# A change to a kernel

A Trainium2 kernel in raw Bass. Each change is traced through the code before it is run; then its result is given, and at the end why.

## The inputs

From the reference program:

~~~python
kernel_name = 'mk_decoder_preln_d1_seqx_r4_1f12a7'
~~~

The reference program's inputs, by name, type and shape:

~~~text
x: float32 [4, 1024, 256]
ctx_1024: float32 [4, 77, 256]
itok_BxS_1_4095: int32 [4, 1024]
L0_attn_in_proj_w: float32 [1024, 256]
L0_attn_conv_w: float32 [512, 1, 4]
L0_attn_x_proj_w: float32 [96, 512]
L0_attn_dt_proj_w: float32 [512, 64]
L0_attn_dt_proj_b: float32 [512]
L0_attn_A_log: float32 [512, 16]
L0_attn_D: float32 [512]
L0_attn_out_proj_w: float32 [256, 512]
L0_xattn_Wq: float32 [256, 256]
L0_xattn_bq: float32 [256]
L0_xattn_Wk: float32 [256, 256]
L0_xattn_bk: float32 [256]
L0_xattn_Wv: float32 [256, 256]
L0_xattn_bv: float32 [256]
L0_xattn_Wo: float32 [256, 256]
L0_xattn_bo: float32 [256]
L0_ffn_gate_w: float32 [8, 256]
L0_ffn_gate_up_w: float32 [8, 2048, 256]
L0_ffn_down_w: float32 [8, 256, 1024]
~~~

## The kernel

This version passes the check below. Parts that the changes do not touch are left out, as marked.

~~~python
import numpy as np
import concourse.bass as bass
from concourse import mybir
from collections import namedtuple
from contextlib import ExitStack
F32, BF16, I32, U32 = mybir.dt.float32, mybir.dt.bfloat16, mybir.dt.int32, mybir.dt.uint32
ACT = mybir.ActivationFunctionType
ALU = mybir.AluOpType
AXX = mybir.AxisListType.X
P = 128
BANK = 512
EPS = 1e-5
# ... lines 13 to 84 left out
def mamba_phase(nc, place, ident, x, in_w, conv_w, xproj_w, dtproj_w, dtproj_b, a_log, d_vec, out_w, ident_c, c_rows_dram, x1, attention):
    NB, T, DM = x.shape
# ... lines 87 to 91 left out
    CT = BANK
    TI = CT // P
    HALVES = T // CT
    NCH = NB * HALVES
# ... lines 96 to 105 left out
    with ExitStack() as ctx:
# ... lines 107 to 204 left out
        def _(sp):
# ... lines 206 to 217 left out
            def c_rows(h):
                return c_rows_dram[(h + 1) // HALVES, :, ((h + 1) % HALVES) * CT:((h + 1) % HALVES + 1) * CT]
# ... lines 220 to 257 left out
        def _(pool):
# ... lines 259 to 264 left out
            def tail_sums(c):
                n = 5 * (c // HALVES)
# ... lines 267 to 279 left out
            def pair(k):
# ... lines 281 to 285 left out
                if c % HALVES == 0 and e + 2 == KE:
# ... lines 287 to 291 left out
            def slot(h, s, at, has_p, has_s, has_e):
# ... lines 293 to 298 left out
                if has_p:
# ... lines 300 to 304 left out
                    if s == 0 and c % HALVES:
                        tail_sums(c)
                    if s == SILU_AT and c % HALVES:
                        pool.wait_ge(tail_step, 5 * (c // HALVES) + 5)
# ... lines 309 to 319 left out
        def _(act):
# ... lines 321 to 349 left out
            def slot(h, s, at, has_p, has_s, has_e):
# ... lines 351 to 383 left out
                if s == SILU_AT and (has_p or has_s):
                    if c and has_p:
                        if c % HALVES:
                            act.wait_ge(tail_added, c // HALVES + 1)
# ... lines 388 to 424 left out
        def _(dve):
            v = nc.vector
            def scan(k):
# ... lines 428 to 431 left out
                if k >= 2 * KE:
                    dve.wait_ge(hc_done, (k - 2 * KE) // 2 + 1)
                    gone = row - 2
                    if e == 0 and gone // N % HALVES == 0:
                        dve.wait_ge(carried, gone // (N * HALVES) * N + gone % N + 1)
                initial = carry[:, n, e:e + 1] if c % HALVES else 0.0
                if c % HALVES and e == 0:
                    dve.wait_ge(carried, c // HALVES * N + n + 1)
                v.tensor_tensor_scan(h_ring[:, n % 2, e, :], a_ring[:, k % A_RING, :], ps[:, BX + k % 2, :], initial,
                                     ALU.mult, ALU.add).then_inc(scan_done, 1)
            def conv(c, e, k):
                done = TAIL * (KE * c + e)
                src, tap = bank("IN", c, e), TAIL - k
                if k == 0:
# ... lines 446 to 449 left out
                    if c % HALVES == 0:
# ... lines 451 to 645 left out
def attention_parts(nc, place, weights, sem, ident, ps, x1, ctx_t, pos, wq, wk, wv, wo, bq, bk, bv, bo, head_mask_c, v_mask_c,
                    inv_freq_c, gate_w, rank_c, route_c, rec_c, blank_c, steps_c, x2, xn2, spare, slots, tables):
    NBR, T, DM = x1.shape
# ... lines 649 to 654 left out
    NC = NBR * T // CH
# ... lines 656 to 658 left out
    UNITS = v_mask_c.shape[1]
    ROWS = [min(P, HP * M - g * P) for g in range(UNITS)]
    REP = 3
    assert (UNITS - 1) * P % M + P <= REP * M and M - 1 + P <= REP * M
# ... lines 663 to 672 left out
    HALVES = 2 * NC
# ... lines 674 to 686 left out
    k_blk, v_all = place("t_k_blk", [P, KD, NBR, HP * M]), place("t_v_all", [P, NBR, UNITS, DM])
    v_mask = place("t_v_mask", [P, UNITS, HP])
# ... lines 689 to 691 left out
    mv1, mv2 = place("t_mv1", [P, TI, 2]), place("t_mv2", [P, TI, 2])
    rstd1, rstd2 = place("t_rstd1", [P, TI]), place("t_rstd2", [P, TI])
    nmr2 = place("t_nmr2", [P, TI])
# ... lines 695 to 722 left out
    ln2, log2, rstd2_ready, xn2_ready = sem("t_ln2"), sem("t_log2"), sem("t_rstd2_ready"), sem("t_xn2_ready")
    nmr2_ready = sem("t_nmr2_ready")
# ... lines 725 to 730 left out
    tr_done, tr_evac, pv_done, o_evac = sem("t_tr_done"), sem("t_tr_evac"), sem("t_pv_done"), sem("t_o_evac")
# ... lines 732 to 736 left out
    V_FILLS = NBR * UNITS // 2
# ... lines 738 to 746 left out
    C5, C6, C7 = NC - 3, NC - 2, NC - 1
# ... lines 748 to 754 left out
    def units(g):
        half, at = g // TI, g % TI
        found = [(half - 2, 4)] if at == 0 else [(half - 1, 0), (half - 1, 1)] if at == 1 else [(half - 1, at)]
        return [(h, u) for h, u in found if 0 <= h < HALVES]
    def products(g):
# ... lines 760 to 762 left out
        return [(h, u) for h, u in found if 0 <= h < HALVES]
# ... lines 764 to 775 left out
    LATE_NT_BANK = {C6: (S_BANK + 3, S_BANK + 2), C7: (S_BANK + 2, S_BANK + 3)}
    LATE_LG_BANK = {C6: J_BANK, C7: S_BANK + 1}
    RK_BANK = {C6: T_BANK, C7: T_BANK + 1}
    def rank_bank(c):
        return ps[:, RK_BANK.get(c, J_BANK), :]
    def o_bank(h):
        return ps[:, LATE_O_BANK if h == HALVES - 1 else O_BANK, :]
# ... lines 783 to 837 left out
    def pool_program(pool):
        tt = nc.gpsimd.tensor_tensor
        def mask_value(b, u):
            pool.wait_ge(v_evac, (b * UNITS + u) // 2 + 1)
# ... lines 842 to 844 left out
        def mask_values(b):
            for u in range(UNITS):
# ... lines 847 to 880 left out
        def drain():
# ... lines 882 to 884 left out
            for c in (C5, C6, C7):
                for n in range(2 * TI):
                    scatter(c, n)
        def slot(g):
# ... lines 889 to 897 left out
                normalise(g - 1)
            if 0 <= c + 1 < NC:
                for k in range(ROPE):
                    if q == ROPE_AT[k]:
                        rope(c + 1, k)
            if 0 <= c < NC and q == 1:
                pool.wait_ge(xn_ready, TI * c + TI)
                tt(xa[c % X_RING][:], xa[c % X_RING][:], bo_bc[:].unsqueeze(1).to_broadcast([P, TI, DM]),
                   ALU.add).then_inc(bo_added, 1)
            if c >= 0 and c % CB == CB - 1 and c // CB + 1 < NBR and q in MASK_AT:
                for u in range(UNITS):
                    if q == MASK_AT[u]:
                        mask_value(c // CB + 1, u)
            for n in range(2 * TI):
                k = chunk_at(g, SCATTER_AT + n)
                if k is not None:
                    scatter(k, n)
        return slot
    def act_program(act):
        a = nc.scalar
        def root(rstd, chain, log, c, ready):
            act.wait_ge(chain, LN * c + LN)
            a.activation(rstd[:], rstd[:], ACT.Ln).then_inc(log, 1)
            act.wait_ge(log, c + 1)
            a.activation(rstd[:], rstd[:], ACT.Exp, scale=-0.5).then_inc(ready, 1)
        def apply(c, out, nmr, rstd, nmr_ready, ready):
            act.wait_ge(nmr_ready, c + 1)
            for i in range(TI):
                a.activation(out[:, i, :], xa[c % X_RING][:, i, :], ACT.Identity, bias=nmr[:, i:i + 1],
                             scale=rstd[:, i:i + 1]).then_inc(ready, 1)
        def exps(g):
            act.wait_ge(max_done, g + 1)
            half = g // TI
            if half >= P_RING and g % TI == 0:
                act.wait_ge(tr_done, UNITS * (half - P_RING) + UNITS)
            src, dst = scores_of(g), probs_of(g)
            for h in range(HP):
                last = a.activation(dst[:, h, :], src[:, h // (HP // 2), h % (HP // 2), :], ACT.Exp,
                                    bias=nmax[:, g % 2, h:h + 1])
            last.then_inc(exp_done, 1)
        def turned(h, u):
            k, n = UNITS * h + u, ROWS[u]
            act.wait_ge(tr_done, k + 1)
            if k >= T_RING:
                act.wait_ge(pv_done, k - T_RING + 1)
            a.activation(pT[0:n, k % T_RING, :], ps[0:n, T_BANK + k % 2, :], ACT.Copy).then_inc(tr_evac, 1)
        def head_out(h):
            act.wait_ge(pv_done, UNITS * h + UNITS)
            if h >= 4 and h % 2 == 0:
                act.wait_ge(out_done, 2 * (h // 2 - 1))
            a.activation(oT[:, h // 2 % 2, h % 2, :], o_bank(h), ACT.Copy).then_inc(o_evac, 1)
        def keys_and_angles():
            act.wait_ge(k_consts, N_K)
            for c in range(KD):
                act.wait_ge(k_done, c + 1)
                a.activation(kT[:, c, :], ps[:, O_BANK, 0:NBR * M], ACT.Identity,
                             bias=bk_col[:, c:c + 1]).then_inc(k_evac, 1)
            act.wait_ge(trig_step, 8)
            a.activation(sin_t[:], ang[:], ACT.Sin).then_inc(sin_done, 1)
            act.wait_ge(trig_step, 10)
            a.activation(cos_t[:], tmp_t[:], ACT.Sin).then_inc(sin_done, 1)
            a.preload_act_table_set(EXP_LN)
        def gap_root(c):
            act.wait_ge(gap_ready, c + 1)
            a.activation(gap[:, c % 2, :], gap[:, c % 2, :], ACT.Exp).then_inc(gap_exp, 1)
        def normed(c):
            if c >= 2:
                act.wait_ge(xn2_kept, 16 * (c - 1))
                act.wait_ge(nt_done, KD * (c - 1))
            apply(c, xn2s[:, c % 2, :, :], nmr2, rstd2, nmr2_ready, xn2_ready)
        def norm_turned(c, i):
            act.wait_ge(nt_done, KD * c + i + 1)
            if i == 0:
                act.wait_ge(lg_done, c)
            a.activation(xn2T[:, i, :], ps[:, LATE_NT_BANK[c][i], :], ACT.Copy).then_inc(late_nt, 1)
        def drain():
            L = HALVES - 1
            turned(L - 1, 4)
            head_out(L - 1)
            turned(L, 0)
# ... lines 978 to 990 stand in the diff
            gap_root(C6)
            norm_turned(C7, 1)
            gap_root(C7)
        def slot(g):
            if g == TOTAL:
                return drain()
            c, q = g // HT, g % HT
            if g == START + 1:
                keys_and_angles()
            if g % TI == 2 and 0 <= g // TI - 2 < HALVES:
                head_out(g // TI - 2)
            if 0 <= g < TOTAL:
                exps(g)
            for h, u in units(g):
                turned(h, u)
            for kind, k, i in jobs(g):
                if kind == "XT":
                    act.wait_ge(xt_done, KD * k + i + 1)
                    if i == 0 and k:
                        act.wait_ge(q_done, 2 * k)
                    a.activation(xnT[:, i, :], job_bank, ACT.Copy).then_inc(emptied, 1)
                if kind == "QT":
                    act.wait_ge(qt_done, KD * k + i + 1)
                    if k >= 2:
                        act.wait_ge(s_done, HT * (k - 2) + HT)
                    a.activation(qT[:, k % 2, i, :], job_bank, ACT.Copy, scale=SCALE).then_inc(emptied, 1)
                if kind == "NT":
                    act.wait_ge(nt_done, KD * k + i + 1)
                    if i == 0 and k:
                        act.wait_ge(lg_done, k)
                    a.activation(xn2T[:, i, :], job_bank, ACT.Copy).then_inc(emptied, 1)
            k = chunk_at(g, GAP_AT)
            if k is not None:
                gap_root(k)
            if q == 0 and 0 <= c - 2 < NC:
                root(rstd2, ln2, log2, c - 2, rstd2_ready)
            if q == 1 and 0 <= c - 2 < NC:
                normed(c - 2)
            if q == 6 and 0 <= c + 2 < NC:
                root(rstd1, ln1, log1, c + 2, rstd1_ready)
        return slot
    def dve_program(dve):
        v = nc.vector
        def step(ins, n):
            ins.then_inc(trig_step, 1)
            dve.wait_ge(trig_step, n)
        def angles():
            dve.wait_ge(angle_consts, N_ANGLE)
            step(v.tensor_copy(pos_f[:], pos_i[:]), 1)
            step(v.tensor_tensor(ang[:], pos_f[:].unsqueeze(2).to_broadcast([P, NC * TI, HD // 2]),
                                 inv_freq[:].unsqueeze(1).to_broadcast([P, NC * TI, HD // 2]), ALU.mult), 2)
            step(v.tensor_scalar(turns[:], ang[:], 1 / TWO_PI, ROUND, ALU.mult, ALU.add), 3)
            step(v.tensor_scalar(turns[:], turns[:], ROUND, None, ALU.subtract), 4)
            for n, part in enumerate((C1, C2, C3)):
                step(v.scalar_tensor_tensor(out=ang[:], in0=turns[:], scalar=-part, in1=ang[:],
                                            op0=ALU.mult, op1=ALU.add), 5 + n)
            step(v.tensor_scalar(ang[:], ang[:], PI_IN, -PI_IN, ALU.min, ALU.max), 8)
            step(v.scalar_tensor_tensor(out=tmp_t[:], in0=ang[:], scalar=-1.0, in1=ang[:],
                                        op0=ALU.mult, op1=ALU.min), 9)
            step(v.tensor_scalar(tmp_t[:], tmp_t[:], np.pi / 2, None, ALU.add), 10)
        def key_blocks():
            dve.wait_ge(k_consts, N_K)
            for c in range(KD):
                dve.wait_ge(k_evac, c + 1)
                for h in range(HP):
                    v.tensor_scalar(k_blk[:, c, :, h * M:(h + 1) * M], kT[:, c, :].rearrange("p (b m) -> p b m", m=M),
                                    mask[:, h:h + 1], None, ALU.mult).then_inc(k_blocks, 1)
        def values(f):
            dve.wait_ge(v_done, f + 1)
            v.tensor_tensor(v_all[:].rearrange("p b g d -> p (b g) d")[:, 2 * f:2 * f + 2, :],
                            ps[:, O_BANK, :].rearrange("p (i d) -> p i d", d=DM),
                            bv_bc[:].unsqueeze(1).to_broadcast([P, 2, DM]), ALU.add).then_inc(v_evac, 1)
        def measure(c, i, st, chain):
            v.bn_stats(st[:, i, :], xa[c % X_RING][:, i, :]).then_inc(chain, 1)
        def spread(c, st, mv, rstd, chain):
            for i in range(TI):
                dve.wait_ge(chain, LN * c + i + 1)
                v.bn_aggr(mv[:, i, :], st[:, i, :]).then_inc(chain, 1)
            dve.wait_ge(chain, LN * c + 2 * TI)
            v.tensor_scalar(rstd[:], mv[:, :, 1], EPS, None, ALU.add).then_inc(chain, 1)
        def apply(c, out, mv, rstd, rstd_ready, ready):
            dve.wait_ge(rstd_ready, c + 1)
            for i in range(TI):
                v.tensor_scalar(out[:, i, :], xa[c % X_RING][:, i, :], mv[:, i, 0:1], rstd[:, i:i + 1],
                                ALU.subtract, ALU.mult).then_inc(ready, 1)
        def shift(c, out, mv, rstd, rstd_ready, ready):
            dve.wait_ge(rstd_ready, c + 1)
            v.scalar_tensor_tensor(out=out[:], in0=mv[:, :, 0], scalar=-1.0, in1=rstd[:],
                                   op0=ALU.mult, op1=ALU.mult).then_inc(ready, 1)
# ... lines 1080 to 1105 left out
        def choose(c, part):
            k = part // 2
            if part == 0:
                if c < C6:
                    wait_emptied(dve, "LG", c)
                else:
                    dve.wait_ge(late_lg, c - C6 + 1)
            if part % 2 == 0:
                then(v.reduce_max(best[:, k, :], by_token(lg[:]), AXX))
                then(v.tensor_tensor(cand[:], lg[:], over_e(best[:, k, :]), ALU.is_equal))
                then(v.scalar_tensor_tensor(out=cand[:], in0=cand[:], scalar=-float(E), in1=over_i(index_past),
                                            op0=ALU.mult, op1=ALU.add))
            else:
                then(v.tensor_reduce(pick[:, k, :], by_token(cand[:]), AXX, ALU.min))
                then(v.tensor_tensor(one[:, k, :, :], over_i(index), over_e(pick[:, k, :]), ALU.is_equal))
            if part == 1:
                then(v.scalar_tensor_tensor(out=lg[:], in0=one[:, 0, :, :], scalar=-3.0e38, in1=lg[:],
                                            op0=ALU.mult, op1=ALU.add))
            if part == 3:
                then(v.tensor_tensor(both[:], one[:, 0, :, :], one[:, 1, :, :], ALU.add))
                v.tensor_tensor_scan(upto[:].rearrange("p e i -> p (e i)"), segment,
                                     both[:].rearrange("p e i -> p (e i)"), 0.0, ALU.mult, ALU.add).then_inc(chosen, 1)
                v.tensor_tensor(gap[:, c % 2, :], best[:, 1, :], best[:, 0, :], ALU.subtract).then_inc(gap_ready, 1)
        def share_out(c):
            dve.wait_ge(gap_exp, c + 1)
            e = gap[:, c % 2, :]
            then(v.tensor_scalar(share[:], e, 1.0, None, ALU.add))
            then(v.reciprocal(share[:], share[:]))
            v.tensor_copy(rec[:, c * TI:(c + 1) * TI, 0, 1], share[:])
            v.tensor_tensor(rec[:, c * TI:(c + 1) * TI, 1, 1], e, share[:], ALU.mult)
        def place(c):
            dve.wait_ge(rk_done, c + 1)
            v.tensor_tensor(base[:, c % 2, :], rank_bank(c)[:, E * TI:E * TI + E],
                            base[:, (c + 1) % 2, :] if c else index_cap, ALU.add)
            then(v.tensor_tensor(where[:], rank_bank(c)[:, 0:E * TI].rearrange("p (e i) -> p e i", e=E),
                                 over_i(base[:, (c + 1) % 2, :] if c else index_cap), ALU.add))
            then(v.tensor_tensor(at[:], one[:], where[:].unsqueeze(1).to_broadcast([P, 2, E, TI]), ALU.mult))
            if c <= C5:
                v.sem_inc(emptied, 1)
            then(v.reduce_sum(pos_f32[:], at[:].rearrange("p k e i -> p k i e"), AXX))
            if c >= 2:
                dve.wait_ge(scattered[c % 2], 16 * 2 * TI * (c // 2))
            v.tensor_copy(pos_u[:, c % 2, :, :], pos_f32[:]).then_inc(placed, 1)
        def list_steps():
            last = base[0:1, (NC + 1) % 2, :]
            then(v.scalar_tensor_tensor(out=count_i[:], in0=route[0:1, 2 * E:3 * E], scalar=-1.0, in1=last,
                                        op0=ALU.mult, op1=ALU.add))
            then(v.tensor_scalar(count_i[:], count_i[:], P - 1, None, ALU.add))
            then(v.tensor_scalar(tiles_i[:], count_i[:], 7, None, ALU.arith_shift_right))
            then(v.tensor_scalar(pairs_i[:], count_i[:], 8, None, ALU.arith_shift_right))
            then(v.tensor_copy(tiles[:], tiles_i[:]))
            then(v.tensor_copy(pairs[:], pairs_i[:]))
            ones = route[0:1, 3 * E + 1:3 * E + 2].to_broadcast([1, E])
            then(v.tensor_tensor_scan(pend[:], ones, pairs[:], 0.0, ALU.mult, ALU.add))
            then(v.tensor_tensor(pstart[:], pend[:], pairs[:], ALU.subtract))
            then(v.tensor_scalar(pstart[:], pstart[:], float(PAIRS), None, ALU.min))
            then(v.tensor_scalar(pend[:], pend[:], float(PAIRS), None, ALU.min))
            then(v.memset(full[:, E:E + 1], 0.0))
            then(v.tensor_tensor(full[:, 0:E], pend[:], pstart[:], ALU.subtract))
            then(v.scalar_tensor_tensor(out=tiles[:], in0=full[:, 0:E], scalar=-2.0, in1=tiles[:],
                                        op0=ALU.mult, op1=ALU.add))
            then(v.tensor_tensor_scan(send[:], ones, tiles[:], 0.0, ALU.mult, ALU.add))
            then(v.tensor_scalar(hop1[:], full[:, 0:E], -2.0 * P, float(CAP), ALU.mult, ALU.add))
            then(v.tensor_scalar(hop2[:], tiles[:], -float(P), float(CAP), ALU.mult, ALU.add))
            then(v.tensor_tensor(dp[:], full[:, 1:E + 1], full[:, 0:E], ALU.subtract))
            then(v.scalar_tensor_tensor(out=hop2[:], in0=dp[:], scalar=2.0 * P, in1=hop2[:], op0=ALU.mult, op1=ALU.add))
            for lo, n, ends, hop in ((0, PAIRS, pend, hop1), (PAIRS, SINGLES, send, hop2)):
                wide = [1, n, E]
                then(v.tensor_tensor(passed[:, lo:lo + n, :], steps[:, 0, lo:lo + n].unsqueeze(2).to_broadcast(wide),
                                     ends[:].unsqueeze(1).to_broadcast(wide), ALU.is_ge))
                then(v.tensor_tensor(hops[:, lo:lo + n, :], passed[:, lo:lo + n, :],
                                     hop[:].unsqueeze(1).to_broadcast(wide), ALU.mult))
            then(v.reduce_sum(eid[:], passed[:], AXX))
            then(v.reduce_sum(first[:], hops[:], AXX))
            then(v.tensor_tensor(first[:], first[:], steps[:, 1, :], ALU.add))
            then(v.tensor_scalar(full[:, 0:1], full[:, 0:1], 2.0 * P, None, ALU.mult))
            then(v.tensor_scalar(first[:, PAIRS:STEPS], first[:, PAIRS:STEPS], full[:, 0:1], None, ALU.add))
            then(v.tensor_scalar(eid[:], eid[:], float(E - 1), None, ALU.min))
            v.tensor_copy(tables[:, 0, :], eid[:]).then_inc(tabled, 1)
            v.tensor_copy(tables[:, 1, :], first[:]).then_inc(tabled, 1)
            v.tensor_scalar(tables[:, 2, :], eid[:], 16.0, 16.0, ALU.mult, ALU.add).then_inc(tabled, 1)
        def measured(c):
            for i in range(TI):
                measure(c, i, stats2, ln2)
            spread(c, stats2, mv2, rstd2, ln2)
        def projected(c, i):
            dve.wait_ge(out_done, 2 * c + i + 1)
            dve.wait_ge(bo_added, c + 1)
            x = xa[c % X_RING][:, 2 * i:2 * i + 2, :]
            v.tensor_tensor(x, ps[:, LATE_OUT_BANK[i], :].rearrange("p (i d) -> p i d", d=DM), x,
                            ALU.add).then_inc(late_out, 1)
        def logits(c):
            dve.wait_ge(lg_done, c + 1)
            v.tensor_copy(lg[:].rearrange("p e i -> p i e"),
                          ps[:, LATE_LG_BANK[c], 0:TI * E].rearrange("p (i e) -> p i e", e=E)).then_inc(late_lg, 1)
        def drain():
            shift(C6, nmr2, mv2, rstd2, rstd2_ready, nmr2_ready)
            choose(C5, 2)
# ... lines 1204 to 1220 stand in the diff
            share_out(C7)
            place(C7)
            list_steps()
        def slot(g):
            if g == TOTAL:
                return drain()
            c, q = g // HT, g % HT
            if g == ANGLES:
                angles()
            if g == START:
                dve.wait_ge(consts, N_CONST)
            if g == START + 1:
                key_blocks()
            if 0 <= g - 1 < TOTAL - 2:
                recip(g - 1)
            if 0 <= g + 1 < TOTAL:
                maxima(g + 1)
            if g >= TOTAL - 2:
                recip(g)
            for kind, k, i in jobs(g):
                if kind == "Q":
                    dve.wait_ge(q_done, 2 * k + i + 1)
                    if k:
                        dve.wait_ge(rope_step, ROPE * k)
                    v.tensor_tensor(q_in[:, 2 * i:2 * i + 2, :], job_bank.rearrange("p (i d) -> p i d", d=DM),
                                    bq_bc[:].unsqueeze(1).to_broadcast([P, 2, DM]), ALU.add).then_inc(emptied, 1)
                if kind == "OUT":
                    dve.wait_ge(out_done, 2 * k + i + 1)
                    dve.wait_ge(bo_added, k + 1)
                    x = xa[k % X_RING][:, 2 * i:2 * i + 2, :]
                    v.tensor_tensor(x, job_bank.rearrange("p (i d) -> p i d", d=DM), x, ALU.add).then_inc(emptied, 1)
                if kind == "LG":
                    dve.wait_ge(lg_done, k + 1)
                    v.tensor_copy(lg[:].rearrange("p e i -> p i e"),
                                  job_bank[:, 0:TI * E].rearrange("p (i e) -> p i e", e=E)).then_inc(emptied, 1)
            for f in range(V_FILLS):
                if g == VALUES_AT[f]:
                    values(f)
            if 0 <= c + 2 < NC:
                if q == 3:
                    dve.wait_ge(x_loaded, 16 * (c + 3))
                if q in (3, 4):
                    for i in (2 * q - 6, 2 * q - 5):
                        measure(c + 2, i, stats1, ln1)
                if q == 5:
                    spread(c + 2, stats1, mv1, rstd1, ln1)
                if q == 7:
                    if c + 2:
                        dve.wait_ge(xt_done, KD * (c + 2))
                    apply(c + 2, xn, mv1, rstd1, rstd1_ready, xn_ready)
            if q == 7 and 0 <= c - 1 < NC:
                wait_emptied(dve, "OUT", c - 1, 1)
                measured(c - 1)
            for part in range(4):
                if chunk_at(g, CHOOSE_AT[part]) is not None:
                    choose(chunk_at(g, CHOOSE_AT[part]), part)
            if chunk_at(g, SHARE_AT) is not None:
                share_out(chunk_at(g, SHARE_AT))
            if chunk_at(g, PLACE_AT) is not None:
                place(chunk_at(g, PLACE_AT))
            if q == 0 and 0 <= c - 2 < NC:
                shift(c - 2, nmr2, mv2, rstd2, rstd2_ready, nmr2_ready)
        return slot
    def pe_program(pe):
        t = nc.tensor
        def keys():
            pe.wait_ge(k_consts, N_K)
            for c in range(KD):
                if c:
                    pe.wait_ge(k_evac, c)
                for n in range(KD):
                    last = t.matmul(ps[:, O_BANK, 0:NBR * M], wk_sb[:, n, c * P:(c + 1) * P], ctx_rep[:, n, :, 0:M],
                                    start=(n == 0), stop=(n == KD - 1))
                last.then_inc(k_done, 1)
        def values(f):
            if f == 0:
                pe.wait_ge(k_evac, KD)
                pe.wait_ge(consts, N_CONST)
            else:
                pe.wait_ge(v_evac, f)
            for i in range(2):
                b, u = (2 * f + i) // UNITS, (2 * f + i) % UNITS
# ... lines 1303 to 1318 left out
        def logits(bank):
            for j in range(TI):
                for m in range(KD):
                    last = t.matmul(bank[:, j * E:(j + 1) * E], xn2T[:, m, j * P:(j + 1) * P], gw_sb[:, m, :],
                                    start=(m == 0), stop=(m == KD - 1))
            last.then_inc(lg_done, 1)
        def ranks(c):
            pe.wait_ge(chosen, c + 1)
            bank, flat = rank_bank(c), upto[:].rearrange("p e i -> p (e i)")
            t.matmul(bank[:, 0:E * TI], rank_w[:, 1, :], flat, start=True, stop=False)
            t.matmul(bank[:, 0:E * TI], rank_w[:, 0, :], both[:].rearrange("p e i -> p (e i)"),
                     start=False, stop=True)
            t.matmul(bank[:, E * TI:E * TI + E], rank_w[:, 1, :], upto[:, :, TI - 1],
                     start=True, stop=True).then_inc(rk_done, 1)
        def job(kind, c, i):
            if nth[kind, c, i]:
                pe.wait_ge(emptied, nth[kind, c, i])
            if kind == "XT":
                pe.wait_ge(xn_ready, TI * c + TI)
                turned(lambda j: xn[:, j, i * P:(i + 1) * P], xt_done)
            if kind == "Q":
                wait_emptied(pe, "XT", c, 1)
                projected(i, lambda m: xnT[:, m, :], wq_sb, q_done)
            if kind == "QT":
                pe.wait_ge(rope_step, ROPE * c + ROPE)
                turned(lambda j: q_rot[:, j, i * P:(i + 1) * P], qt_done)
            if kind == "OUT":
                pe.wait_ge(o_evac, 2 * c + 2)
                projected(i, lambda m: oT[:, c % 2, m, :], wo_sb, out_done)
            if kind == "NT":
                pe.wait_ge(xn2_ready, TI * c + TI)
                turned(lambda j: xn2s[:, c % 2, j, i * P:(i + 1) * P], nt_done)
            if kind == "LG":
                wait_emptied(pe, "NT", c, 1)
                logits(job_bank)
            if kind == "RK":
                ranks(c)
        def scores(g):
            c, hf, i = step_of(g)
            if g % TI == 0:
                wait_emptied(pe, "QT", c, hf)
            if g >= 2:
                pe.wait_ge(exp_done, g - 1)
            for n in range(2):
                last = t.matmul(ps[:, S_BANK + 2 * (g % 2) + n, 0:HM], qT[:, c % 2, hf, i * P:(i + 1) * P],
                                k_blk[:, hf, c // CB, n * HM:(n + 1) * HM], start=True, stop=True)
            last.then_inc(s_done, 1)
        def turn(h, u):
            k, n = UNITS * h + u, ROWS[u]
            if u == 0:
                pe.wait_ge(norm_done, TI * h + TI)
            if k >= 2:
                pe.wait_ge(tr_evac, k - 1)
            for i in range(TI):
                last = t.transpose(ps[0:n, T_BANK + k % 2, i * P:(i + 1) * P],
                                   probs[:, h % P_RING, i, u * P:u * P + n], ident[:])
            last.then_inc(tr_done, 1)
        def times_v(h, u):
            k, n = UNITS * h + u, ROWS[u]
            b = h // 2 // CB
            pe.wait_ge(tr_evac, k + 1)
            if u == 0:
                pe.wait_ge(v_masked, UNITS * b + UNITS)
                if h == 0:
                    pe.wait_ge(v_evac, V_FILLS)
                if h == HALVES - 1:
                    pe.wait_ge(exp_done, TOTAL - 1)
                elif h:
                    pe.wait_ge(o_evac, h)
            t.matmul(o_bank(h), v_all[0:n, b, u, h % 2 * P:(h % 2 + 1) * P], pT[0:n, k % T_RING, :],
                     start=(u == 0), stop=(u == UNITS - 1)).then_inc(pv_done, 1)
        def late_nt_job(c, i):
            pe.wait_ge(xn2_ready, TI * c + TI)
            if c == C6:
                pe.wait_ge(exp_done, TOTAL)
            else:
                pe.wait_ge(late_nt, 2 - i)
            turned(lambda j: xn2s[:, c % 2, j, i * P:(i + 1) * P], nt_done, ps[:, LATE_NT_BANK[c][i], :])
        def late_out_job(i):
            pe.wait_ge(o_evac, HALVES)
            projected(i, lambda m: oT[:, C7 % 2, m, :], wo_sb, out_done, ps[:, LATE_OUT_BANK[i], :])
        def late_lg_job(c):
            if c == C6:
                pe.wait_ge(emptied, nth["RK", C5, 0] + 1)
                pe.wait_ge(late_nt, 2)
            else:
                pe.wait_ge(late_out, 1)
                pe.wait_ge(late_nt, 4)
            logits(ps[:, LATE_LG_BANK[c], :])
        def drain():
            L = HALVES - 1
            turn(L - 1, 4)
            times_v(L - 1, 3)
            times_v(L - 1, 4)
            turn(L, 0)
            turn(L, 1)
            times_v(L, 0)
# ... lines 1416 to 1435 stand in the diff
            if g == TOTAL:
                return drain()
            if g == -1:
                pe.wait_ge(k_blocks, KD * HP)
            if 0 <= g + 1 < TOTAL:
                scores(g + 1)
            for h, u in units(g):
                turn(h, u)
            todo = jobs(g)
            ahead = 1 if g < TOTAL else 0
            for kind, c, i in todo[:ahead]:
                job(kind, c, i)
            for h, u in products(g):
                times_v(h, u)
            for kind, c, i in todo[ahead:]:
                job(kind, c, i)
            if g == START:
                keys()
            for f in range(V_FILLS):
                if g == VALUES_AT[f]:
                    values(f)
        return slot
    return Parts(load_constants, keep_chunks, pool_program, act_program, dve_program, pe_program, FIRST, TOTAL + 1)
def tiles_of(s):
    return (2 * s, 2 * s + 1) if s < PAIRS else (PAIRS + s,)
def expert_weights(place, sem, tables, slots, gate_up_w, down_w):
    E, D, F2 = gate_up_w.shape
    KD, KF = D // P, F2 // 2 // P
    NSLOT = slots.shape[0]
    w1 = [place(f"e_w1_{n}", [P, KD, F2]) for n in range(W1_RING)]
    w2 = place("e_w2", [P, E, KF, D])
    meta = place("e_meta", [P, 2 * PAIRS + SINGLES, 2])
    w1_loaded = [sem(f"e_w1_loaded{i}") for i in range(W1_RING)]
    w1_part = [sem(f"e_w1_part{i}") for i in range(W1_PARTS)]
    w2_loaded = sem("e_w2_loaded")
    meta_loaded = [sem(f"e_meta_loaded{i}") for i in range(M_RING)]
    def load_w1(sp, s):
        e = sp.value_load(tables[0:1, 0, s:s + 1], min_val=0, max_val=E - 1)
        for c in range(KD):
            sp.dma_start(w1[s % W1_RING][:, c, :], gate_up_w[bass.ds(e, 1), c * P:(c + 1) * P, :].rearrange(
                "a p f -> (a p) f")).then_inc(w1_loaded[s % W1_RING], 16)
    def load_w1_part(sp, g):
        e = sp.value_load(tables[0:1, 0, 0:1], min_val=0, max_val=E - 1)
        n = F2 // 2 // W1_PARTS
        for c in range(KD):
            sp.dma_start(
                w1[0][:, c, :].rearrange("p (w f) -> p w f", w=2)[:, :, g * n:(g + 1) * n],
                gate_up_w[bass.ds(e, 1), c * P:(c + 1) * P, :].rearrange("a p (w f) -> (a p) w f", w=2)[:, :, g * n:(g + 1) * n]
            ).then_inc(w1_part[g], 16)
    def load_w2(sp, e):
        if e:
            sp.wait_ge(w2_loaded, 16 * e)
        sp.dma_start(w2[:, e, :, :], down_w[e].rearrange("(c p) d -> p c d", p=P)).then_inc(w2_loaded, 16)
    def load_meta(sp, s):
        row = sp.value_load(tables[0:1, 1, s:s + 1], min_val=0, max_val=NSLOT - 2 * P)
        n, lo = len(tiles_of(s)), tiles_of(s)[0]
        sp.dma_start(meta[:, lo:lo + n, :], slots[bass.ds(row, n * P), :].rearrange("(i p) d -> p i d", p=P)) \
            .then_inc(meta_loaded[s % M_RING], 16)
    return Weights(w1, w2, meta, w1_loaded, w1_part, w2_loaded, meta_loaded, load_w1, load_w1_part, load_w2, load_meta)
def experts_phase(nc, place, ident, weights, xn2, tables, out):
    w1, w2, meta = weights.w1, weights.w2, weights.meta
    w1_loaded, w1_part = weights.w1_loaded, weights.w1_part
    w2_loaded, meta_loaded = weights.w2_loaded, weights.meta_loaded
    _, E, KF, D = w2.shape
    F = KF * P
    KD = D // P
    X_RING = 4
    TILES = 2 * PAIRS + SINGLES
    chunks_of = [KF // 4 if len(tiles_of(s)) == 2 else KF // 2 for s in range(STEPS)]
    groups_of = [KF // n for n in chunks_of]
    first_group = [sum(groups_of[:s]) for s in range(STEPS + 1)]
    w1_loads_of = [len(range(s % W1_RING or W1_RING, s + 1, W1_RING)) for s in range(STEPS)]
    loads_of = [sum(len(tiles_of(r)) for r in range(s % X_RING, s + 1, X_RING)) for s in range(STEPS)]
    with ExitStack() as ctx:
        def sem(name):
            return ctx.enter_context(nc.semaphore(name))
        who = place("e_who", [P, TILES], U32)
        xg = place("e_xg", [P, X_RING, 2, D])
        xT = place("e_xT", [P, 2, KD, 2 * P])
        gact = place("e_gact", [P, 2, BANK])
# ... lines 1516 to 1675 left out
def decoder_layer(nc, a, out):
    NB, T, DM = a["x"].shape
# ... lines 1678 to 1690 left out
        def place(name, shape, dt=F32):
            return nc.alloc_sbuf_tensor_at(name, shape, dt, offset=start + 4 * MAP[name])
# ... lines 1693 to 1704 left out
def kernel(**inputs):
# ... lines 1706 to 1708 left out
    B, T, D = i["x"].shape
# ... lines 1710 to 1748 left out
~~~

## The check

Each version is built for the chip and then run in the instruction-level simulator with its race detector on. The run must end, and the outputs must be finite and agree with the reference within bounds. A version can fail by a data race, a semaphore race, a deadlock, NaN or inf, wrong values, a read of memory that it has not written, or a refusal by the build. The simulator fills memory that was never written with NaN and refuses most reads of bytes that still belong to an earlier tile. The race detector takes semaphore waits and drains, with what follows from them, as order. Queue order serves between TensorE's matmuls and transposes, except in the row-tile case below; on another engine it does not order a compute instruction's write after an earlier compute instruction's read, whatever the distance. It also counts as data races, when nothing orders them, two engines on one PSUM bank and 32-partition quadrant, reads included; two matmuls from different row tiles of one tiling mode into one bank and quadrant; and two Pool instructions in which different Q7 cores both read or both write the same 16 partitions, the cores being counted from each operand's start partition. A wait on an engine's compute instruction covers its earlier compute instructions. Most reads of SBUF or PSUM bytes last written under another tensor's name are refused, padding included.

## Change 1, to the kernel above

~~~diff
--- before.py
+++ after.py
@@ -978,13 +978,13 @@
             root(rstd2, ln2, log2, C6, rstd2_ready)
             turned(L, 1)
             gap_root(C5)
+            normed(C6)
             turned(L, 2)
-            normed(C6)
+            norm_turned(C6, 0)
             turned(L, 3)
+            norm_turned(C6, 1)
             turned(L, 4)
             head_out(L)
-            norm_turned(C6, 0)
-            norm_turned(C6, 1)
             root(rstd2, ln2, log2, C7, rstd2_ready)
             normed(C7)
             norm_turned(C7, 0)
@@ -1204,17 +1204,16 @@
             choose(C5, 3)
             share_out(C5)
             place(C5)
+            logits(C6)
+            for part in range(4):
+                choose(C6, part)
+            share_out(C6)
+            place(C6)
             projected(C7, 0)
             projected(C7, 1)
             dve.wait_ge(late_out, 2)
             measured(C7)
-            logits(C6)
-            choose(C6, 0)
             shift(C7, nmr2, mv2, rstd2, rstd2_ready, nmr2_ready)
-            for part in range(1, 4):
-                choose(C6, part)
-            share_out(C6)
-            place(C6)
             logits(C7)
             for part in range(4):
                 choose(C7, part)
@@ -1416,20 +1415,20 @@
             job("RK", C5, 0)
             turn(L, 2)
             times_v(L, 1)
+            late_nt_job(C6, 0)
             turn(L, 3)
             times_v(L, 2)
+            late_nt_job(C6, 1)
             turn(L, 4)
             times_v(L, 3)
+            late_lg_job(C6)
             times_v(L, 4)
-            late_nt_job(C6, 0)
             late_out_job(0)
             late_out_job(1)
-            late_nt_job(C6, 1)
-            late_lg_job(C6)
+            pe.wait_ge(tr_evac, UNITS * HALVES)
+            ranks(C6)
             late_nt_job(C7, 0)
             late_nt_job(C7, 1)
-            pe.wait_ge(tr_evac, UNITS * HALVES)
-            ranks(C6)
             late_lg_job(C7)
             ranks(C7)
         def slot(g):
~~~

### Trace

1. The hunks, in order.
- ACT drain: `normed(C6)` moves ahead of `turned(L, 2)`. `norm_turned(C6, 0)` and `(C6, 1)` move between the later `turned` calls. This touches xn2s, xn2T, banks S_BANK+3 and S_BANK+2, xn2_ready, late_nt.
- DVE drain: `logits(C6)`, all four `choose(C6, part)`, `share_out(C6)` and `place(C6)` move ahead of `projected(C7, 0)`, `projected(C7, 1)` and `measured(C7)`. This touches lg, gap, share, rec, base, J_BANK, T_BANK, late_lg, gap_ready, gap_exp, rk_done, late_out, ln2.
- PE drain: `late_nt_job(C6, 0/1)` and `late_lg_job(C6)` move among the turns and products. The tr_evac wait and `ranks(C6)` move ahead of the C7 transposes.

2. ACT against PE around the first hunk. `late_nt_job(C6, 0)` waits `xn2_ready` for C6, incremented by `normed(C6)`. That needs nmr2_ready from `shift(C6, ...)`, the first DVE drain call, which needs rstd2_ready from `root(... C6 ...)`, earlier on ACT. PE `turn(L, 2)` is issued before the job and `times_v(L, 1)` needs only `turned(L, 1)`. `turned(L, 2)` then finds its tr_done. No cycle.

3. Do the next turns close a cycle? `times_v(L, 2)` needs `turned(L, 2)`, which precedes `norm_turned(C6, 0)` on ACT. `turned(L, 3)` needs `turn(L, 3)`, and that needs only the evacuation of (L, 1). `norm_turned(C6, 1)` needs `late_nt_job(C6, 1)`, placed after `times_v(L, 2)`. `late_lg_job(C6)` waits `late_nt` 2, which ACT gives before `turned(L, 4)`, whose `turn(L, 4)` is already issued. All advance.

4. Does an early C6 transpose hit live scores? `late_nt_job` for C6 keeps `pe.wait_ge(exp_done, TOTAL)`, and each exps waits for `max_done`, so the score banks have been read. The number of LATE_O_BANK is left out. Its first product waits `exp_done, TOTAL - 1`, which does not cover the last step's banks. A clash with S_BANK+2 or +3 is not shown by any printed line.

5. J_BANK for the C6 logits: `pe.wait_ge(emptied, nth["RK", C5, 0] + 1)` is met by the `sem_inc` in `place(C5)`. DVE reaches it: `share_out(C5)` needs `gap_root(C5)`, on ACT after `turned(L, 1)`, and `ranks(C5)` is the `job("RK", C5, 0)` already issued. So `logits(C6)` on DVE gets its lg_done.

6. DVE continues: `choose(C6, 0)` waits `late_lg` 1, given by `logits(C6)`. Part 3 increments `chosen` and `gap_ready` to C6+1. `share_out(C6)` follows with `dve.wait_ge(gap_exp, c + 1)`, value C6+1. Who raises gap_exp to that? Only `gap_root` increments it, once per chunk; `gap_root(C5)` gives C5+1 = C6. The next one is `gap_root(C6)`.

7. Where does `gap_root(C6)` sit on ACT? The hunk ends at line 990 with `norm_turned(C7, 0)`, and the printed next line is `gap_root(C6)`. Ahead of it on the same in-order queue are `head_out(L)`, `root(rstd2, ln2, log2, C7, rstd2_ready)`, `normed(C7)` and `norm_turned(C7, 0)`. The root waits `act.wait_ge(chain, LN * c + LN)` on ln2 for C7.

8. Who raises ln2 for C7? `measured(C7)`: four `bn_stats`, then `spread` with four `bn_aggr` and one `tensor_scalar`. Slots call `measured(c - 1)` only at q == 7, so with g below TOTAL c - 1 reaches at most C6, and C7 is left to the drain. In the new DVE order `measured(C7)` stands after `share_out(C6)`, `place(C6)`, both `projected` calls and `dve.wait_ge(late_out, 2)`. DVE waits at `share_out(C6)` for ACT's `gap_root(C6)`, while ACT waits at `root(C7)` for DVE's `measured(C7)`. Neither wait has another source. The cycle is closed on every schedule.

9. Did the old order have it? There `measured(C7)` and `shift(C7, ...)` preceded `share_out(C6)`, so the root, `normed(C7)` and then `gap_root(C6)` could run. The change moved share_out without moving `gap_root(C6)`.

10. PE remaining: `late_out_job` waits `o_evac, HALVES`, met by `head_out(L)` before the ACT stall. `ranks(C6)` waits tr_evac, all raised by then, and `chosen` C6+1, raised by step 6. Whether LATE_OUT_BANK shares T_BANK is left out. The DVE reads in `projected` come after the stall, so such a clash would not be met first. `late_nt_job(C7, 0)` then waits for xn2_ready, behind the same stall.

11. Forecast: one fault is certain, the DVE/ACT cycle through gap_exp and ln2. The moves in steps 2 to 5 show no earlier failure. The simulation should stop with DVE in `share_out(C6)` and ACT in `root(C7)`.

Verdict before the run: it deadlocks (chance of passing: 2 in 100).

### Result

The version deadlocked.

~~~text
DeadlockException: Deadlock detected!
simulate(): machine quiescent with 15 timeline(s) still parked — deadlock:
  Core 0: ACT waits for DVE, DVE waits for ACT.
  Core 0: ACT is stuck at I-5326 (Activation, kernel.py:920): t_ln2 (Sem135) is 63 and must be >= 72. DVE I-9578 (BNStats, kernel.py:1064) would add 1, but comes 14 instructions after I-9555, where DVE is stuck; 8 more instructions would add to it.
~~~

## Trying a fix

Steps 6 to 8 found it. The message's ACT I-5326 at t_ln2 63 of 72 is the C7 `root`; DVE's I-9578 is the missing `bn_stats`. Repair: raise `gap_exp` for C6 before that root, so the early DVE `share_out(C6)` can stay.

~~~diff
--- before.py
+++ after.py
@@ -986,8 +986,8 @@
             turned(L, 4)
             head_out(L)
+            gap_root(C6)
             root(rstd2, ln2, log2, C7, rstd2_ready)
             normed(C7)
             norm_turned(C7, 0)
-            gap_root(C6)
             norm_turned(C7, 1)
             gap_root(C7)
~~~

After `head_out(L)`, `gap_root(C6)` waits only for `gap_ready` from `choose(C6, 3)`, whose logits have both transposes evacuated. DVE then passes `share_out(C6)`; `ranks(C6)` needs nothing from the C7 root, so `place(C6)` and `measured(C7)` follow. No count changes. The remaining risk is a hidden bank clash: `ranks(C6)` now writes T_BANK before `projected` reads LATE_OUT_BANK, whose numbers are left out. The waits suggest they are likely distinct. Chance of passing: 87 in 100.

The patched version passed the check.

The run confirms the cure: the cycle is gone and no second fault shows; no chip run was made. The patch gives up nothing of the change. `gap_root(C6)` now precedes the C7 root, but that root needs `measured(C7)`, which DVE issues after `share_out(C6)` and `place(C6)` anyway, so the patch adds no order between the two that the new DVE order does not already force. The forecast's distinct banks were a guess at left-out numbers; the pass shows no conflict, not the numbers.

## Why change 1 failed

The rule comes from the code: explicit waits on in-order queues form a cycle when each queue holds, behind its own wait, the increment that the other needs. Before the change `measured(C7)` and `shift(C7, ...)` came before `share_out(C6)`, which kept these lines safe. The Trainium skill's page "PSUM — Partial Sum Buffer" calls the ScalarE and VectorE queues strict FIFO, so a chip would hang too (not run).

The trace in hindsight. The trace's forecast was right. Step 8 decided it, with steps 6 and 7 placing `gap_root(C6)` behind the C7 root; these hold.

Steps 4 and 10 left open LATE_O_BANK and LATE_OUT_BANK, whose numbers are not printed. The patched version keeps the same PE order and passes, so the simulator objects to neither.

To carry over. When a block with a cross-engine wait is moved earlier on one queue, find the instruction on the other queue that meets it and list every wait ahead of that instruction; none may depend on work now placed behind the moved block.
